# A change to a kernel

A Trainium2 kernel in raw Bass. Each change is traced through the code before it is run; then its result is given, and at the end why.

## The inputs

From the reference program:

~~~python
kernel_name = 'mk_audio_tower_d2_tok_audfeat256_r4_43ecfc'
~~~

The reference program's inputs, by name, type and shape:

~~~text
x: float32 [32, 750, 64]
L0_tok_score_proj: float32 [64, 1]
L0_attn_ln_gamma: float32 [64]
L0_attn_ln_beta: float32 [64]
L0_attn_Wq: float32 [64, 64]
L0_attn_bq: float32 [64]
L0_attn_Wk: float32 [64, 64]
L0_attn_bk: float32 [64]
L0_attn_Wv: float32 [64, 64]
L0_attn_bv: float32 [64]
L0_attn_Wpos: float32 [64, 64]
L0_attn_u_bias: float32 [4, 16]
L0_attn_v_bias: float32 [4, 16]
L0_attn_Wout: float32 [64, 64]
L0_attn_bout: float32 [64]
L0_ffn_gate_w: float32 [64, 8]
L0_ffn_gate_b: float32 [8]
L0_ffn_W1: float32 [8, 64, 128]
L0_ffn_b1: float32 [8, 128]
L0_ffn_W2: float32 [8, 128, 64]
L0_ffn_b2: float32 [8, 64]
L1_attn_x_r: float32 [8, 2048, 64]
L1_attn_y: float32 [8, 2048, 64]
L1_attn_W_in: float32 [64, 64]
L1_attn_b_in: float32 [64]
L1_attn_W_slice: float32 [8, 64]
L1_attn_b_slice: float32 [64]
L1_attn_temperature: float32 [1, 8, 1, 1]
L1_attn_W_q: float32 [8, 8]
L1_attn_b_q: float32 [8]
L1_attn_W_k: float32 [8, 8]
L1_attn_b_k: float32 [8]
L1_attn_W_v: float32 [8, 8]
L1_attn_b_v: float32 [8]
L1_attn_W_out: float32 [64, 64]
L1_attn_b_out: float32 [64]
L1_ffn_hl_w: float32 [4, 16, 64]
L1_ffn_hl_b: float32 [4, 16]
L1_ffn_wq: float32 [4, 4, 16, 16]
L1_ffn_wk: float32 [4, 16, 16]
L1_ffn_wv: float32 [4, 16, 16]
L1_ffn_gate_w: float32 [4, 4, 64]
L1_ffn_gate_b: float32 [4, 4]
L1_ffn_ln_g: float32 [16]
L1_ffn_ln_b: float32 [16]
L1_ffn_fc1_w: float32 [16, 16]
L1_ffn_fc1_b: float32 [16]
L1_ffn_fc2_w: float32 [16, 16]
L1_ffn_fc2_b: float32 [16]
L1_ffn_fnorm_g: float32 [16]
L1_ffn_fnorm_b: float32 [16]
L1_ffn_fgate_w: float32 [4, 64]
~~~

## The kernel

This version passes the check below. Parts that the changes do not touch are left out, as marked.

~~~python
from contextlib import ExitStack
import numpy as np
import concourse.bass as bass
from concourse import mybir
F32 = mybir.dt.float32
BF16 = mybir.dt.bfloat16
ALU = mybir.AluOpType
ACT = mybir.ActivationFunctionType
AX = mybir.AxisListType.X
NB = 32
N_IN = 750
S = N_IN // 2
D = 64
TP = 125
CI = N_IN // TP
NT = S // TP
H0, DH = 4, 16
NE, DE = 8, 128
HS, DS, G = 8, 8, 64
PS = HS // 2
DS1 = DS + 1
# ... lines 22 to 28 left out
class Pack:
    def __init__(self):
        self.parts, self.at, self.width = [], {}, 0
    def add(self, name, array):
        array = np.asarray(array)
        rows, shape = array.shape[0], array.shape[1:]
        cols = int(np.prod(shape))
        self.at[name] = (rows, self.width, shape)
        self.parts.append(array.reshape(rows, cols))
        self.width += cols
    def build(self, dtype):
        out = np.zeros((128, self.width), dtype)
        at = 0
        for part in self.parts:
            out[:part.shape[0], at:at + part.shape[1]] = part
            at += part.shape[1]
        return out
    def view(self, tile, name):
        rows, at, shape = self.at[name]
        v = tile[0:rows, at:at + int(np.prod(shape))]
# ... lines 49 to 53 left out
def shape_constants():
    f, b = Pack(), Pack()
    f.add("ident", np.eye(128))
# ... lines 57 to 72 left out
    last = np.zeros((TP, NT, H0))
# ... lines 74 to 95 left out
    b.add("earlier", np.tile(np.tril(np.ones((NE, NE)), -1).reshape(1, NE * NE), (TP, 1)))
    f.add("slice_block", np.kron(np.eye(HS), np.full((DS1, DS1), 1 / np.sqrt(np.float64(DS)))))
    own_pair = np.zeros((HS * DS1, PS, G))
    for h in range(HS):
        own_pair[h * DS1:(h + 1) * DS1, h // 2] = 1.0
# ... lines 101 to 110 left out
def weight_layout(w):
    k = Pack()
    z = lambda *s: np.zeros(s, np.float32)
    def over(matrix, *rows):
        out = z(96, matrix.shape[1])
        out[:matrix.shape[0]] = matrix
        for n, r in enumerate(rows):
            out[matrix.shape[0] + n] = r
        return out
    g = {n[len("L0_attn_"):]: v for n, v in w.items() if n.startswith("L0_attn_")}
    k.add("score_w", np.broadcast_to(w["L0_tok_score_proj"].reshape(1, D), (TP, D)))
    k.add("gamma", g["ln_gamma"].reshape(D, 1))
    k.add("beta", g["ln_beta"].reshape(D, 1))
    wq = over(g["Wq"], g["bq"], g["u_bias"].reshape(D))
    wk = over(g["Wk"], g["bk"])
    wv = over(g["Wv"], g["bv"])
    cq, ck = z(96, 2, 128), z(96, 2, 128)
    for h in range(H0):
        at = 64 if h % 2 == 0 else 0
        cq[:, h // 2, at:at + DH] = wq[:, h * DH:(h + 1) * DH]
        ck[:, h // 2, at:at + DH] = wk[:, h * DH:(h + 1) * DH]
# ... lines 132 to 134 left out
    va[:, :, :DH] = wv.reshape(96, H0, DH)
    va[D, :, DH] = 1.0
    k.add("wq_tok", wq)
    k.add("wv_aug", va.reshape(96, 128))
    k.add("wkv_next", np.concatenate([wk, wv], 1))
    k.add("wout", over(g["Wout"], g["bout"]))
    qT = z(DH, H0, 66)
    qT[:, :, :D] = g["Wq"].reshape(D, H0, DH).transpose(2, 1, 0)
    qT[:, :, D] = g["bq"].reshape(H0, DH).T
    qT[:, :, D + 1] = g["v_bias"].T
    posT = g["Wpos"].reshape(D, H0, DH).transpose(2, 1, 0)
# ... lines 146 to 148 left out
    k.add("gate_w", over(m["gate_w"], m["gate_b"]))
# ... lines 150 to 156 left out
    k.add("w_in", over(a["W_in"], a["b_in"]))
    inT = z(DS1, HS, D + 1)
    inT[:DS, :, :D] = a["W_in"].reshape(D, HS, DS).transpose(2, 1, 0)
    inT[:DS, :, D] = a["b_in"].reshape(HS, DS).T
    inT[DS, :, D] = 1.0
    k.add("w_inT", inT)
    k.add("w_slice", np.concatenate([a["W_slice"], a["b_slice"][None, :]]))
    k.add("temperature", np.broadcast_to(a["temperature"].reshape(1, HS), (96, HS)))
    k.add("wq_sT", np.tile(np.concatenate([a["W_q"], a["b_q"][None, :]]).T, (1, HS)))
    k.add("wk_sT", np.tile(np.concatenate([a["W_k"], a["b_k"][None, :]]).T, (1, HS)))
    wv9 = np.concatenate([a["W_v"], a["b_v"][None, :]])
    bdv = z(HS * DS1, PS, DS)
# ... lines 169 to 175 stand in the diff
    wide = z(96, HE, 32)
    wide[:, :, :DH2] = sx.reshape(96, HE, DH2)
    wide[D, :, DH2] = 1.0
    k.add("w_sx_wide", wide.reshape(96, 128))
    k.add("w_sxT", np.concatenate([l["hl_w"].reshape(D, D), l["hl_b"].reshape(D, 1)], 1))
    heads = z(D, 4, HE, 2, DH2)
    for n in range(HE):
# ... lines 183 to 187 left out
    k.add("w_heads", heads.reshape(D, 4, 128))
# ... lines 189 to 193 left out
    k.add("gate_b2", np.broadcast_to(l["gate_b"].reshape(1, QE), (TP, QE)))
    for name in ("ln_g", "ln_b", "fnorm_g", "fnorm_b"):
        k.add(name, np.broadcast_to(l[name].reshape(1, DH2), (TP, DH2)))
    for name in ("fc1", "fc2"):
# ... lines 198 to 200 left out
        k.add(name, over(block, np.tile(l[name + "_b"], HE)))
    k.add("fgate", l["fgate_w"].T)
    k.add("wposT_swap", posT.reshape(DH, H0, D // 2, 2)[..., ::-1].reshape(DH, H0, D))
# ... lines 204 to 206 left out
        self.sem, self.base, self.n = sem, 0, 0
    def up(self, instruction):
        instruction.then_inc(self.sem, 1)
        self.n += 1
    def wait(self, eng):
        eng.wait_ge(self.sem, self.base + self.n)
    def link(self, eng, instruction):
        self.up(instruction)
        self.wait(eng)
def wait(eng, sem, value):
    if not isinstance(value, int) or value > 0:
        eng.wait_ge(sem, value)
# ... lines 219 to 237 left out
def alive(b, n):
    return not isinstance(b, int) or 0 <= b < n
class Core:
    def __init__(self, nc, ctx, packs, nb):
        self.nc, self.nb = nc, nb
        fpack, bpack, wpack = packs
        self.sb = lambda name, shape, dt=F32: ctx.enter_context(nc.sbuf_tensor(name, shape, dt))
        self.sem = lambda name: nc.alloc_semaphore(name=name)
# ... lines 246 to 248 left out
        self.F = lambda name: fpack.view(self.fc, name)
        self.B = lambda name: bpack.view(self.bc, name)
        self.W = lambda name: wpack.view(self.wc, name)
        self.bank = ctx.enter_context(nc.psum_tensor("psum", [128, 8, 512], F32))
        self.h = self.sb("h_all", [TP, nb, NT * D])
        self.half = self.sb("minus_half", [TP, 4 * NT])
def score_tokens(k, x_dram, fpack_dram, bpack_dram, wpack_dram, s_dram, t):
    nc, nb = k.nc, k.nb
# ... lines 257 to 265 left out
    W, F = k.W, k.F
    with ExitStack() as ctx:
# ... lines 268 to 287 left out
        def _(dve):
            own = Tally(dve_own)
            nc.vector.memset(k.half[:], -0.5).then_inc(half_set, 1)
            own.link(dve, nc.vector.memset(t.xT[:], 0.0))
            own.up(nc.vector.memset(t.xT[D:D + 2], 1.0))
# ... lines 293 to 303 left out
            w = W("score_w").rearrange("p (o f) -> p o f", o=1).to_broadcast((TP, chunk, D))
# ... lines 305 to 324 left out
            for par in range(2):
                for h in range(H0):
                    at = 0 if h % 2 == 0 else D
# ... lines 328 to 336 left out
        def _(pe):
# ... lines 338 to 345 left out
            for n, (a, e) in enumerate(groups):
                nc.tensor.transpose(k.bank[0:e - a, n, 0:TP], t.score[:, a:e],
                                    F("ident")[0:TP, 0:TP]).then_inc(s_turned, 1)
class SelectAttend:
    def __init__(self, k, ctx):
        nb = k.nb
        sb = lambda name, shape, dt=F32: ctx.enter_context(k.nc.sbuf_tensor(name, shape, dt))
# ... lines 353 to 366 left out
        self.xT = sb("xT", [96, 2, S + 1])
# ... lines 368 to 388 left out
def select_attend(k, t, x_dram, s_dram):
    nc, nb, F, B, W, bank = k.nc, k.nb, k.F, k.B, k.W, k.bank
    sem = lambda n: k.sem("a_" + n)
    row_loaded, x_loaded, ranked, hot_ready, gathered, h_copied = map(sem, ("row_loaded", "x_loaded", "ranked", "hot", "gathered", "h_copied"))
    var_ready, rstd_ready, xn_ready, x_turned, xT_ready = map(sem, ("var", "rstd", "xn", "x_turned", "xT"))
# ... lines 394 to 396 left out
    m_ready, m_free, e_ready, e_done, pv_done = map(sem, ("m_ready", "m_free", "e_ready", "e_done", "pv_done"))
    neg_ready, neg_turned, maxT_ready, snext_ready, enext_ready = map(sem, ("neg", "neg_turned", "maxT", "snext", "enext"))
    cT_ready, ctx_turned, tok_ready, ctx_ready, ctxT_turned, ctxT_ready, out_ready, out_added = map(
        sem, ("cT", "c_turned", "tok", "ctx", "ctx_turned", "ctxT", "out", "out_added"))
    own_dve, own_act, own_pool, own_pe, own_sp = map(sem, ("own_dve", "own_act", "own_pool", "own_pe", "own_sp"))
# ... lines 402 to 409 left out
    with nc.Block() as block:
# ... lines 411 to 425 left out
        def _(pe):
            def project(b, par, third):
                xT = t.xT[:, par, :]
# ... lines 429 to 452 left out
            def scores_for_exp(b, par, n):
# ... lines 454 to 467 left out
                nc.tensor.matmul(out[:, 4 * TP - w:4 * TP], B("ident_b")[0:TP, 0:TP], B("m_up_k")[:, 2 * TP - w:],
                                 start=False, stop=True, skip_group_check=True).then_inc(e_ready, 1)
            def scores_for_max(b, par, n):
# ... lines 471 to 484 left out
                nc.tensor.matmul(out[:, c0:c0 + w], B("ident_b")[0:TP, 0:TP], B("m_up_q")[:, 0:w],
                                 start=False, stop=True, skip_group_check=True).then_inc(m_ready, 1)
            def weigh_values(b, par, n):
# ... lines 488 to 491 left out
                for part, q0, c0, cols in k_unit(jt):
                    last = nc.tensor.matmul(bank[32 * h:32 * h + 32, 3, q0:q0 + cols],
                                            t.v_aug[:, par, jt, 32 * h:32 * h + 32], t.E[:, n % 4, c0:c0 + cols],
                                            start=(jt == 0 and part == 0), stop=(jt == NT - 1 and part == 1),
                                            skip_group_check=True)
# ... lines 497 to 509 left out
            def project_out(b):
                pe.wait_ge(ctxT_ready, b + 1)
                for it in range(NT):
                    last = nc.tensor.matmul(bank[0:TP, 3, it * D:(it + 1) * D], t.ctxT[:, it * TP:(it + 1) * TP],
                                            W("wout"), start=True, stop=True)
                last.then_inc(out_ready, 1)
            def turn_max(b):
                pe.wait_ge(neg_ready, b + 1)
                pe.wait_ge(pa_free, min(5 * b + 9, 5 * nb) if isinstance(b, int) else b * 5 + 9)
# ... lines 519 to 538 left out
            def step(r, par):
                b1, b2, b3 = r - 1, r - 2, r - 3
# ... lines 541 to 563 left out
        def _(dve):
# ... lines 565 to 622 left out
            def divide(b, par):
                dve.wait_ge(enext_ready, b + 1)
                e = t.e_next[:, par, :]
                wide = lambda v: v.rearrange("p (a o) -> p a o", o=1).to_broadcast((TP, NT * H0, DH))
                own.up(nc.vector.tensor_tensor(t.e_v[:], t.v_next[:, par].rearrange("p a (h d) -> p (a h) d", h=H0),
                                               wide(e), ALU.mult))
                own.wait(dve)
                dve.wait_ge(ctx_turned, b + 1)
                c = bank[0:TP, 3, 0:NT * 128].rearrange("p (a d) -> p a d", d=32)
                den = flat3(t.den[:])
                own.link(dve, nc.vector.tensor_tensor(den, c[:, :, DH], e, ALU.add))
                own.up(nc.vector.reciprocal(den, den))
                wait(dve, ctxT_turned, b)
                own.link(dve, nc.vector.tensor_tensor(t.e_v[:], c[:, :, 0:DH], t.e_v[:], ALU.add))
                for it in range(NT):
                    heads = slice(it * H0, (it + 1) * H0)
                    last = nc.vector.tensor_tensor(t.ctx[:, it, 0:D].rearrange("p (h d) -> p h d", h=H0), t.e_v[:, heads, :],
                                                   den[:, heads].rearrange("p (h o) -> p h o", o=1)
                                                   .to_broadcast((TP, H0, DH)), ALU.mult)
                last.then_inc(ctx_ready, 1)
# ... lines 643 to 666 left out
            def step(r, par):
                b1, b2, b3 = r - 1, r - 2, r - 3
# ... lines 669 to 693 left out
        def _(act):
            def projections(b, par, third):
# ... lines 696 to 698 left out
                if third < 2:
                    for i in range(2):
                        act.wait_ge(pa_ready, n + 2 * third + i + 1)
                        for h in (2 * third, 2 * third + 1):
                            at = D if h % 2 == 0 else 0
# ... lines 704 to 713 left out
                nc.scalar.copy(flat3(t.v_aug[:, par]), bank[0:TP, 2, 0:NT * 128]).then_inc(pa_free, 1)
# ... lines 715 to 719 left out
            def keep_context(b):
                act.wait_ge(pv_done, (b + 1) * NU)
                wait(act, ctx_turned, b)
                nc.scalar.copy(t.cT[:], bank[:, 3, 0:S]).then_inc(cT_ready, 1)
            def keep_divided(b):
                act.wait_ge(ctxT_turned, b + 1)
                wait(act, out_ready, b)
                nc.scalar.copy(t.ctxT[0:D, :], bank[0:D, 3, 0:S]).then_inc(ctxT_ready, 1)
            def keep_max(b, par):
                act.wait_ge(neg_turned, b + 1)
                wait(act, e_ready, (b - 1) * NU)
                nc.scalar.copy(t.maxT[:, par, :], bank[0:96, 2, 0:S]).then_inc(maxT_ready, 1)
# ... lines 732 to 736 left out
            def receive(b, par):
                act.wait_ge(x_turned, b + 1)
                wait(act, pv_ready, (b - 1) * 6)
                nc.scalar.activation(t.xT[0:D, par, 0:S], bank[0:D, 0, 0:S], ACT.Identity, bias=W("beta"),
                                     scale=W("gamma")).then_inc(xT_ready, 1)
            def step(r, par):
                b1, b2, b3 = r - 1, r - 2, r - 3
# ... lines 744 to 762 left out
        def _(pool):
            own = Tally(own_pool)
            def rotations(b, par):
                wait(pool, e_ready, (b - 1) * NU)
                for p in range(2):
                    pool.wait_ge(pv_free, b * 6 + 2 * p + 2)
                    for h in (2 * p, 2 * p + 1):
                        at = 0 if h % 2 == 0 else D
# ... lines 771 to 786 left out
class Norm:
    def __init__(self, k, ctx, phase, bank=0, slots=2):
        nc = k.nc
        self.bank = k.bank[:, bank]
        sb = lambda name, shape, dt=F32: ctx.enter_context(nc.sbuf_tensor(phase + name, shape, dt))
        sem = lambda n: k.sem(phase + n)
# ... lines 793 to 795 left out
        self.rstd, self.xn, self.xT = sb("rstd", [TP, NT]), sb("xn", [TP, NT, 128]), sb("xT", [96, slots, S])
# ... lines 797 to 808 left out
        for it in range(NT):
# ... lines 810 to 813 left out
        for it in range(NT):
            last = nc.vector.bn_aggr(self.mv[:, it, :], self.stats[:, it, :])
        last.then_inc(self.var, 1)
    def take_root(self, pool, b):
        nc = self.k.nc
        pool.wait_ge(self.var, b + 1)
        nc.gpsimd.tensor_tensor(self.rstd[:], self.mv[:, :, 1], self.k.F("eps")[:, 0:NT], ALU.add).then_inc(self.root_own, 1)
# ... lines 821 to 827 left out
        for it in range(NT):
# ... lines 829 to 834 left out
        for it in range(NT):
# ... lines 836 to 838 left out
    def keep(self, act, b, par, users):
# ... lines 840 to 843 left out
        nc.scalar.copy(self.xT[0:D, par, :], self.bank[0:D, 0:S]).then_inc(self.kept, 1)
def experts(k):
    nc, nb, F, B, W, bank = k.nc, k.nb, k.F, k.B, k.W, k.bank
    with ExitStack() as ctx:
        sb = lambda name, shape, dt=F32: ctx.enter_context(nc.sbuf_tensor("x_" + name, shape, dt))
        sem = lambda n: k.sem("x_" + n)
        norm = Norm(k, ctx, "xn_", slots=3)
# ... lines 851 to 860 left out
        hid_ready, gelu_done, spread, weighed, down = map(sem, ("hid", "gelu", "spread", "weighed", "down"))
        y_kept, out_ready, added, own_dve = map(sem, ("y_kept", "out", "added", "own_dve"))
        own_x = [Tally(sem("own" + n)) for n in ("pe", "act", "pool")]
# ... lines 864 to 866 left out
        def _(pe):
            pe.wait_ge(cleared, 1)
            def up(b, par, e):
                n = b * NE + e
                if e == 0:
                    pe.wait_ge(cw_kept, b + 1)
                wait(pe, gelu_done, n - 1)
                nc.tensor.matmul(bank[:, 2 + e % 2, 0:S], W("w1")[:, e, :], norm.xT[:, par, :], start=True,
                                 stop=True).then_inc(hid_ready, 1)
                wait(pe, weighed, n - 1)
                nc.tensor.matmul(bank[:, 4 + e % 2, 0:S], B("pick_expert")[:, e, :], partsT[:, par, :], start=True,
                                 stop=True).then_inc(spread, 1)
            def go_down(b, e):
# ... lines 880 to 883 left out
                at = D * (e % 2)
                nc.tensor.matmul(bank[at:at + D, 6, 0:S], W("w2")[:, e, :], hidw[:, e % 2, :], start=e < 2,
                                 stop=e >= NE - 2, skip_group_check=True).then_inc(down, 1)
# ... lines 887 to 899 left out
            def finish(b, slot):
                par = (slot - 2) % 3
                pe.wait_ge(y_kept, b + 1)
                wait(pe, added, b)
# ... lines 904 to 910 left out
            def step(r, par):
                b1, b2 = r - 1, r - 2
                for e in range(NE):
# ... lines 914 to 923 left out
                    if alive(b1, nb) and e == 7:
                        pe.wait_ge(norm.kept, min(r + 1, nb) if isinstance(r, int) else r + 1)
# ... lines 926 to 931 left out
        def _(act):
# ... lines 933 to 937 left out
            def keep_weights(b, par):
                act.wait_ge(cw_turned, b + 1)
                wait(act, spread, (b - 2) * NE)
                nc.scalar.copy(partsT[0:3 * NE, par, :], bank[0:3 * NE, 0, 0:S])
                wait(act, out_ready, b - 2)
                nc.scalar.copy(partsTf[:, par, :], bank[0:3 * NE, 0, 0:S]).then_inc(cw_kept, 1)
            def step(r, par):
# ... lines 945 to 952 left out
                if alive(b2, nb):
                    act.wait_ge(down, b2 * NE + NE)
                    wait(act, out_ready, b2)
                    nc.scalar.copy(yT[:], bank[:, 6, 0:S]).then_inc(y_kept, 1)
            rounds(act, step, 2, own_x[1], nb, 3)
        @block.vector
        def _(dve):
            own = Tally(own_dve)
# ... lines 961 to 970 left out
            over_e = lambda a: a.rearrange("p (t o) -> p t o", o=1).to_broadcast((TP, NT, NE))
# ... lines 972 to 978 left out
            def choose(b, third):
                if third == 0:
                    dve.wait_ge(exp_ready, b + 1)
                    own.link(dve, nc.vector.tensor_reduce(total[:], v3(prob[:]), AX, ALU.add))
                    own.link(dve, nc.vector.reciprocal(total[:], total[:]))
                    own.link(dve, nc.vector.tensor_tensor(v3(prob[:]), v3(prob[:]), over_e(total[:]), ALU.mult))
                    other = prob[:].rearrange("p (t o e) -> p t o e", t=NT, o=1).to_broadcast((TP, NT, NE, NE))
                    mine = prob[:].rearrange("p (t e o) -> p t e o", t=NT, o=1).to_broadcast((TP, NT, NE, NE))
                    own.up(nc.vector.tensor_tensor(same[:], other, mine, ALU.is_equal))
                    own.up(nc.vector.tensor_tensor(ahead[:], other, mine, ALU.is_gt))
                if third == 1:
                    own.wait(dve)
                    early = B("earlier").rearrange("p (o e) -> p o e", o=1).to_broadcast((TP, NT, NE * NE))
# ... lines 992 to 1005 left out
            def step(r, par):
                b1, b2, b3 = r - 1, r - 2, r - 3
                if alive(r, nb):
                    norm.start(dve, r)
                for e in range(NE):
# ... lines 1011 to 1018 left out
                    if alive(b3, nb) and e == 1:
                        add(b3)
            def add(b):
                dve.wait_ge(out_ready, b + 1)
                h = one(k.h, b)
                nc.vector.tensor_tensor(h, h, bank[0:TP, 7, 0:NT * D], ALU.add).then_inc(added, 1)
            rounds(dve, step, 3, own, nb, 3)
        @block.gpsimd
        def _(pool):
            def step(r, par):
                if alive(r, nb):
# ... lines 1030 to 1032 left out
                    nc.gpsimd.tensor_tensor(prob[:], F("euler"), shifted[:], ALU.pow).then_inc(exp_ready, 1)
            rounds(pool, step, 2, own_x[2], nb)
def slices(k):
    nc, nb, F, B, W, bank = k.nc, k.nb, k.F, k.B, k.W, k.bank
    R = HS * DS1
    with ExitStack() as ctx:
        sb = lambda name, shape, dt=F32: ctx.enter_context(nc.sbuf_tensor("s_" + name, shape, dt))
        sem = lambda n: k.sem("s_" + n)
        norm = Norm(k, ctx, "sn_")
# ... lines 1042 to 1053 stand in the diff
            sem, ("e", "e_turned", "eT", "summed", "tin", "slices"))
        tok_ready, tok_turned, tokT_ready, keys_ready, kqv_ready, kq_kept, s_ready = map(
# ... lines 1056 to 1063 stand in the diff
        @block.tensor
        def _(pe):
            for h in range(HS):
                nc.tensor.matmul(bank[0:D + 1, 6, h * G:(h + 1) * G], W("w_inT")[:, h, :], W("w_slice"),
                                 start=True, stop=True)
            nc.tensor.matmul(bank[0:R, 7, 0:R], W("wq_sT"), W("wk_sT"), start=True, stop=True).then_inc(folded, 1)
            pe.wait_ge(set_up, 1)
            pe.wait_ge(folded_kept, 1)
            def logits(b, par):
                pe.wait_ge(norm.kept, b + 1)
                wait(pe, tok_ready, b)
                for it in range(NT):
                    last = nc.tensor.matmul(bank[0:TP, 1, it * D:(it + 1) * D], tile(norm.xT, par, it), W("w_in"),
# ... lines 1077 to 1079 left out
                for it in range(NT):
                    nc.tensor.matmul(bank[0:TP, 2 + it, :], tile(norm.xT, par, it), WL[:], start=True,
                                     stop=True).then_inc(l_ready, 1)
            def turn_weights(b, p):
                pe.wait_ge(e_done, b + 1)
                wait(pe, eT_done, b * PS + p - 1)
                for it in range(NT):
                    last = nc.tensor.transpose(bank[:, 6 + p % 2, it * TP:(it + 1) * TP], E[:, it, p * 128:(p + 1) * 128],
                                               F("ident")[0:TP, 0:TP])
                last.then_inc(g_ready, 1)
            def gather_slices(b):
                pe.wait_ge(tin_ready, b + 1)
                flat = tin[:].rearrange("p (t h) d -> p t (h d)", t=NT)
                for p in range(PS):
                    for it in range(NT):
                        last = nc.tensor.matmul(bank[:, 1, p * 2 * DS1:(p + 1) * 2 * DS1],
                                                E[:, it, p * 128:(p + 1) * 128],
                                                flat[:, it, p * 2 * DS1:(p + 1) * 2 * DS1],
                                                start=it == 0, stop=it == NT - 1)
                last.then_inc(sl_ready, 1)
            def turn_tokens(b):
                pe.wait_ge(tok_ready, b + 1)
                wait(pe, OB_ready, b)
                nc.tensor.transpose(bank[:, 5, 0:128], tok[:], F("ident")).then_inc(tok_turned, 1)
            def project(b):
                pe.wait_ge(tokT_ready, b + 1)
                nc.tensor.matmul(bank[0:R, 5, 0:128], MB[:], tokT[:], start=True, stop=True)
                nc.tensor.matmul(bank[:, 5, 128:128 + PS * DS], tokT[:], W("wv_s"), start=True,
                                 stop=True).then_inc(kqv_ready, 1)
            def scores(b):
                pe.wait_ge(kq_kept, b + 1)
                pe.wait_ge(keys_ready, b + 1)
                nc.tensor.matmul(bank[:, 5, 0:PS * G], kq[:], keys[:].rearrange("p a g -> p (a g)"), start=True,
                                 stop=True).then_inc(s_ready, 1)
            def turn_attention(b):
                pe.wait_ge(eA_done, b + 1)
                for p in range(PS):
                    last = nc.tensor.transpose(bank[:, 5, p * 128:(p + 1) * 128], EA[:, p, :], F("ident"))
                last.then_inc(eA_turned, 1)
            def attend(b):
                pe.wait_ge(eAT_kept, b + 1)
                for p in range(PS):
                    last = nc.tensor.matmul(bank[:, 5, p * DS:(p + 1) * DS], EAT[:, p * 128:(p + 1) * 128],
                                            vals[:, p * DS:(p + 1) * DS], start=True, stop=True)
# ... lines 1124 to 1151 stand in the diff
                if one_:
                    logits(b1, 1 - par)
# ... lines 1154 to 1164 stand in the diff
                if two:
                    turn_attention(b2)
                if one_:
                    turn_weights(b1, 2)
                    turn_weights(b1, 3)
# ... lines 1170 to 1178 stand in the diff
        def _(act):
            def exps(b):
                act.wait_ge(sh_ready, (b + 1) * NT)
                wait(act, sl_ready, b)
                nc.scalar.activation(E[:], shifted[:], ACT.Exp).then_inc(e_done, 1)
            def keep_weights(b, par, p):
                act.wait_ge(g_ready, b * PS + p + 1)
                wait(act, out_ready, b - 1)
                nc.scalar.copy(ET[:, par, p, :], bank[:, 6 + p % 2, 0:S]).then_inc(eT_done, 1)
            def keep_projected(b):
                act.wait_ge(kqv_ready, b + 1)
                wait(act, o_ready, b)
                nc.scalar.copy(kq[:], bank[0:R, 5, 0:128])
                nc.scalar.copy(vals[:], bank[:, 5, 128:128 + PS * DS]).then_inc(kq_kept, 1)
            def attention_exps(b):
                act.wait_ge(shA_ready, b + 1)
                wait(act, OB_ready, b)
                for hh in range(2):
                    rows = slice(hh * G, (hh + 1) * G)
                    last = nc.scalar.activation(EA[rows, :, rows], shA[rows], ACT.Exp)
                last.then_inc(eA_done, 1)
            def step(r, par):
                b1, b2, b3 = r - 1, r - 2, r - 3
# ... lines 1202 to 1211 stand in the diff
                    exps(b1)
                    keep_weights(b1, 1 - par, 0)
                    keep_weights(b1, 1 - par, 1)
                if two:
                    act.wait_ge(eA_turned, b2 + 1)
                    wait(act, o_ready, b2)
                    nc.scalar.copy(EAT[:], bank[:, 5, :]).then_inc(eAT_kept, 1)
# ... lines 1219 to 1224 stand in the diff
        @block.vector
        def _(dve):
# ... lines 1227 to 1238 stand in the diff
                own.up(nc.vector.memset(owned[hh * G:(hh + 1) * G, :, at:at + 1], 1.0))
            own.link(dve, nc.vector.reciprocal(rtemp[:], W("temperature")))
            dve.wait_ge(folded, 1)
            own.up(nc.vector.tensor_tensor(WL[0:D + 1].rearrange("p (h g) -> p h g", h=HS),
                                           bank[0:D + 1, 6, :].rearrange("p (h g) -> p h g", h=HS),
                                           rtemp[0:D + 1].rearrange("p (h o) -> p h o", o=1)
                                           .to_broadcast((D + 1, HS, G)), ALU.mult))
            nc.vector.tensor_tensor(MB[:], bank[0:R, 7, 0:R], F("slice_block"), ALU.mult).then_inc(folded_kept, 1)
            nc.vector.memset(norm.carry[:], 0.0).then_inc(set_up, 1)
            def less_max(b, it):
                by_head = lambda v: v.rearrange("p (h g) -> p h g", h=HS)
                own_top = top[:, it * HS:(it + 1) * HS]
                dve.wait_ge(l_ready, b * NT + it + 1)
                own.link(dve, nc.vector.tensor_reduce(own_top, by_head(bank[0:TP, 2 + it, :]), AX, ALU.max))
                wait(dve, e_done, b)
# ... lines 1254 to 1270 stand in the diff
                sl = bank[:, 1, 0:R].rearrange("p (a e) -> p a e", a=PS)
                for hh in range(2):
                    rows = slice(hh * G, (hh + 1) * G)
                    last = nc.vector.tensor_scalar(rnorm[rows, :], sl[rows, :, hh * DS1 + DS], 1e-5, None, ALU.add)
                own.link(dve, last)
                own.link(dve, nc.vector.reciprocal(rnorm[:], rnorm[:]))
                for hh in range(2):
                    rows, cols = slice(hh * G, (hh + 1) * G), slice(hh * DS1, hh * DS1 + DS)
                    last = nc.vector.tensor_tensor(owned[rows, :, cols], sl[rows, :, cols],
                                                   rnorm[rows, :].rearrange("p (a o) -> p a o", o=1)
                                                   .to_broadcast((G, PS, DS)), ALU.mult)
                last.then_inc(tok_ready, 1)
            def turned_tokens(b):
# ... lines 1284 to 1291 left out
                nc.vector.tensor_tensor(keys[:], F("own_pair"), bothT[:].rearrange("p (o g) -> p o g", o=1)
                                        .to_broadcast((R, PS, G)), ALU.mult).then_inc(keys_ready, 1)
            def shift(b):
                dve.wait_ge(s_ready, b + 1)
                sc = bank[:, 5, 0:PS * G].rearrange("p (a g) -> p a g", a=PS)
                own.link(dve, nc.vector.tensor_reduce(topA[:], sc, AX, ALU.max))
                wait(dve, eA_done, b)
                nc.vector.tensor_tensor(shA[:], sc, topA[:].rearrange("p (a o) -> p a o", o=1)
                                        .to_broadcast((128, PS, G)), ALU.subtract).then_inc(shA_ready, 1)
            def attended(b):
                dve.wait_ge(eA_done, b + 1)
                own.link(dve, nc.vector.tensor_reduce(sumA[:], EA[:], AX, ALU.add))
                own.link(dve, nc.vector.reciprocal(sumA[:], sumA[:]))
                dve.wait_ge(o_ready, b + 1)
                wait(dve, out_ready, b)
                o = bank[:, 5, 0:PS * DS].rearrange("p (a d) -> p a d", a=PS)
                for hh in range(2):
                    rows = slice(hh * G, (hh + 1) * G)
                    last = nc.vector.tensor_tensor(OB[rows, :, hh * DS:(hh + 1) * DS], o[rows],
                                                   sumA[rows, :].rearrange("p (a o) -> p a o", o=1)
                                                   .to_broadcast((G, PS, DS)), ALU.mult)
# ... lines 1313 to 1326 stand in the diff
                nc.vector.tensor_tensor(h, h, bank[0:TP, 0, 0:NT * D], ALU.add).then_inc(added, 1)
            def step(r, par):
                b1, b2, b3 = r - 1, r - 2, r - 3
                one_, two, three = alive(b1, nb), alive(b2, nb), alive(b3, nb)
                if two:
                    slice_tokens(b2)
                if three:
                    out(b3, 1 - par)
# ... lines 1335 to 1338 left out
                    less_max(b1, 1)
                if two:
                    shift(b2)
                if one_:
                    less_max(b1, 2)
                if three:
                    add(b3)
# ... lines 1346 to 1352 stand in the diff
                    attended(b2)
            rounds(dve, step, 3, own, nb)
        @block.gpsimd
        def _(pool):
            def step(r, par):
                if alive(r, nb):
                    norm.take_root(pool, r)
            rounds(pool, step, 3, own_x[2], nb)
def first_heads(k, res):
    nc, W, bank = k.nc, k.W, k.bank
    with ExitStack() as ctx:
        norm = Norm(k, ctx, "f_")
        ready, read, own_dve = k.sem("f_ready"), k.sem("f_read"), k.sem("f_own_dve")
        block = ctx.enter_context(nc.Block())
        @block.vector
        def _(dve):
            norm.clear(dve, Tally(own_dve))
            for b in range(HE):
# ... lines 1371 to 1373 left out
                nc.vector.tensor_copy(res[:, :, b * DH2:(b + 1) * DH2],
# ... lines 1375 to 1380 left out
        def _(pe):
            for b in range(HE):
# ... lines 1383 to 1385 left out
                for it in range(NT):
                    last = nc.tensor.matmul(bank[0:TP, 1, it * DH2:(it + 1) * DH2],
                                            norm.xT[:, b % 2, it * TP:(it + 1) * TP],
                                            W("w_sx")[:, b * DH2:(b + 1) * DH2], start=True, stop=True)
# ... lines 1390 to 1394 left out
def query_experts(k, res, qk_dram, out):
    nc, nb, F, B, W, bank = k.nc, k.nb, k.F, k.B, k.W, k.bank
# ... lines 1397 to 1403 left out
    with ExitStack() as ctx:
        sb = lambda name, shape, dt=F32: ctx.enter_context(nc.sbuf_tensor("qe_" + name, shape, dt))
        sem = lambda n: k.sem("q_" + n)
        norm = Norm(k, ctx, "qn_", 1)
# ... lines 1408 to 1429 left out
        folded, set_up, p_ready, nz_ready, nz_done, v_kept = map(sem, ("folded", "set_up", "p", "nz", "nz_done", "v_kept"))
        hi_done, rest_ready, parts_done, parts_stored, stacked = map(sem, ("hi", "rest", "parts", "parts_stored", "stacked"))
        m_ready, m_read, neg_ready, neg_turned, maxT_kept = map(sem, ("m", "m_read", "neg", "neg_turned", "maxT"))
        max_stacked = sem("max_stacked")
        e_ready, e_done, v_done, c_kept = map(sem, ("e", "e_done", "v_done", "c_kept"))
        sel_ready, sel_read, g_ready, gex_done, sq_ready, sq_done, vs_ready, root_done = map(
            sem, ("sel", "sel_read", "g", "gex", "c", "sq", "vs", "root"))
        fx_ready, fx_turned, fxT_kept, h1_ready, r1_done, h1T_ready, h2_ready = map(
            sem, ("fx", "fx_turned", "fxT", "h1", "r1", "h1T", "h2"))
        fo_ready, fo_turned, foT_kept, fl_ready, fs_ready, fex_done, h_ready, stored = map(
            sem, ("fo", "fo_turned", "foT", "fl", "fs", "fex", "h", "stored"))
        own_dve, own_pool = sem("own_dve"), sem("own_pool")
        own_x = [Tally(sem("own" + n)) for n in ("pe", "act", "sp")]
# ... lines 1443 to 1473 left out
        def _(pe):
            for e in range(NP + 1):
                last = nc.tensor.matmul(bank[0:D + 1, 4, e * 128:(e + 1) * 128], W("w_sxT"),
                                        W("w_heads")[:, e, :], start=True, stop=True)
            last.then_inc(folded, 1)
            pe.wait_ge(set_up, 1)
            def project(b, i):
                x = norm.xT[:, 0, :]
# ... lines 1482 to 1492 left out
                else:
                    pe.wait_ge(v_kept, b + 1)
                    nc.tensor.matmul(bank[:, 1, 0:S], W("w_sx_wide"), x, start=True, stop=True).then_inc(nz_ready, 1)
# ... lines 1496 to 1531 left out
            def turn_max(b):
                pe.wait_ge(neg_ready, b + 1)
                pe.wait_ge(nz_done, min(b + 2, nb) if isinstance(b, int) else b + 2)
# ... lines 1535 to 1538 left out
            def tail(b, n):
# ... lines 1540 to 1551 left out
                        last = nc.tensor.transpose(bank[:, 3, it * TP:(it + 1) * TP], fx[:, it, :], F("ident")[0:TP, 0:TP])
                    last.then_inc(fx_turned, 1)
                if n == 15:
                    pe.wait_ge(fxT_kept, b + 1)
                    nc.tensor.matmul(bank[0:D, 3, 0:S], W("fc1"), fxT[:], start=True, stop=True).then_inc(h1_ready, 1)
# ... lines 1557 to 1565 left out
                        last = nc.tensor.transpose(bank[:, 3, it * TP:(it + 1) * TP], fo[:, it, :], F("ident")[0:TP, 0:TP])
# ... lines 1567 to 1573 left out
            def step(r, par):
                b1, b2, b3 = r - 1, r - 2, r - 3
# ... lines 1576 to 1602 left out
        def _(act):
            def first_part(b, i):
# ... lines 1605 to 1607 left out
                nc.scalar.copy(parts[:, 0, i, :], bank[:, 1, 0:S]).then_inc(hi_done, 1)
            def keep_values(b, par):
                act.wait_ge(p_ready, (b + 1) * (NP + 1))
                wait(act, v_done, (b - 2) * NU)
                nc.scalar.copy(flat3(v_aug[:, par]), bank[0:TP, 1, 0:NT * 128]).then_inc(v_kept, 1)
# ... lines 1613 to 1618 left out
            def tail(b, n):
# ... lines 1620 to 1631 left out
                if n == 14:
                    act.wait_ge(fx_turned, b + 1)
                    wait(act, h1T_ready, b)
                    nc.scalar.copy(fxT[0:D, :], bank[0:D, 3, 0:S]).then_inc(fxT_kept, 1)
# ... lines 1636 to 1638 left out
                if n == 25:
                    act.wait_ge(fo_turned, b + 1)
                    wait(act, fl_ready, b)
                    nc.scalar.copy(foT[:], bank[0:D, 3, 0:S]).then_inc(foT_kept, 1)
# ... lines 1643 to 1645 left out
            def step(r, par):
                b1, b2, b3 = r - 1, r - 2, r - 3
                for n in range(NU + LAG):
                    if alive(b2, nb):
                        if n == 1:
                            act.wait_ge(neg_turned, b2 + 1)
                            wait(act, max_stacked, b2 * 16)
                            nc.scalar.copy(maxT[:], bank[0:QE, 1, 0:S]).then_inc(maxT_kept, 1)
# ... lines 1654 to 1670 left out
        def _(dve):
# ... lines 1672 to 1722 left out
            def tail(b, par, n):
# ... lines 1724 to 1731 left out
                if n == 4:
# ... lines 1733 to 1737 left out
                    nc.vector.tensor_tensor(heads, heads, gtop[:].rearrange("p (a o) -> p a o", o=1)
                                            .to_broadcast((TP, NT * HE, EE)), ALU.subtract).then_inc(g_ready, 1)
# ... lines 1740 to 1812 left out
            def step(r, par):
                b1, b2, b3 = r - 1, r - 2, r - 3
# ... lines 1815 to 1872 left out
def tower(nc, nb, x, fpack, bpack, wpack, packs, s_dram, qk_dram, out):
    with ExitStack() as ctx:
# ... lines 1875 to 1883 left out
        res = k.sb("first_heads", [TP, NT, D])
# ... lines 1885 to 1899 left out
    nb = x.shape[0]
# ... lines 1901 to 1906 left out
~~~

## The check

Each version is built for the chip and then run in the instruction-level simulator with its race detector on. The run must end, and the outputs must be finite and agree with the reference within bounds. A version can fail by a data race, a semaphore race, a deadlock, NaN or inf, wrong values, a read of memory that it has not written, or a refusal by the build. The simulator fills memory that was never written with NaN and refuses most reads of bytes that still belong to an earlier tile. The race detector takes semaphore waits and drains, with what follows from them, as order. Queue order serves between TensorE's matmuls and transposes, except in the row-tile case below; on another engine it does not order a compute instruction's write after an earlier compute instruction's read, whatever the distance. It also counts as data races, when nothing orders them, two engines on one PSUM bank and 32-partition quadrant, reads included; two matmuls from different row tiles of one tiling mode into one bank and quadrant; and two Pool instructions in which different Q7 cores both read or both write the same 16 partitions, the cores being counted from each operand's start partition. A wait on an engine's compute instruction covers its earlier compute instructions. Most reads of SBUF or PSUM bytes last written under another tensor's name are refused, padding included.

## Change 1, to the kernel above

~~~diff
--- before.py
+++ after.py
@@ -169,7 +169,10 @@
     for h in range(HS):
         bdv[h * DS1:(h + 1) * DS1, h // 2] = wv9
     k.add("wv_s", bdv.reshape(HS * DS1, PS * DS))
-    k.add("w_out_s", over(a["W_out"], a["b_out"]))
+    pairs = z(HS // 2, 32, D)
+    pairs[:, :2 * DS] = a["W_out"].reshape(HS // 2, 2 * DS, D)
+    k.add("w_out_s", pairs.reshape(128, D))
+    k.add("b_out_s", over(z(D, D), a["b_out"]))
     l = {n[len("L1_ffn_"):]: v for n, v in w.items() if n.startswith("L1_ffn_")}
     sx = over(l["hl_w"].reshape(D, D).T, l["hl_b"].reshape(D))
     k.add("w_sx", sx)
@@ -1042,12 +1045,12 @@
         WL, MB, rtemp = sb("WL", [96, HS * G]), sb("MB", [R, R]), sb("rtemp", [96, HS])
         top, shifted = sb("top", [TP, NT * HS]), sb("shifted", [TP, NT, HS * G])
         E, ET = sb("E", [TP, NT, HS * G]), sb("ET", [128, 2, PS, S])
-        rsum, sumv, tin = sb("rsum", [TP, 2, NT * HS]), sb("sum", [TP, NT * HS]), sb("tin", [TP, NT * HS, DS1])
+        rsum, sumv, tin = sb("rsum", [TP, NT * HS]), sb("sum", [TP, NT * HS]), sb("tin", [TP, NT * HS, DS1])
         rnorm, tok, tokT, bothT = sb("rnorm", [128, PS]), sb("tok", [128, 128]), sb("tokT", [R, 128]), sb("bothT", [R, G])
         keys, kq, vals = sb("keys", [R, PS, G]), sb("kq", [R, 128]), sb("vals", [128, PS * DS])
         topA, shA, EA, EAT = sb("topA", [128, PS]), sb("shA", [128, PS, G]), sb("EA", [128, PS, 128]), sb("EAT", [128, PS * 128])
-        sumA, OB = sb("sumA", [128, PS]), sb("OB", [128, PS, 2 * DS])
-        att, attT = sb("att", [TP, NT, 128]), sb("attT", [96, S])
+        sumA, OB = sb("sumA", [128, PS]), sb("OB", [128, PS, 32])
+        rwide, rT, attT = sb("rwide", [TP, NT, 128]), sb("rT", [128, 2, S]), sb("attT", [128, S])
         set_up, folded, folded_kept = sem("set_up"), sem("folded"), sem("folded_kept")
         t_ready, l_ready, sh_ready = map(sem, ("t", "logits", "shifted"))
         e_done, g_ready, eT_done, summed, tin_ready, sl_ready = map(
@@ -1056,8 +1059,8 @@
             sem, ("tok", "tok_turned", "tokT", "keys", "kqv", "kq_kept", "scores"))
         shA_ready, eA_done, eA_turned, eAT_kept, o_ready, OB_ready, out_ready = map(
             sem, ("shA", "eA", "eA_turned", "eAT", "o", "OB", "out"))
-        att_ready, att_turned, attT_kept, res_ready, added, own_dve = map(
-            sem, ("att", "att_turned", "attT", "res", "added", "own_dve"))
+        rwide_ready, r_turned, rT_kept, att_ready, res_ready, added, own_dve = map(
+            sem, ("rwide", "r_turned", "rT", "att", "res", "added", "own_dve"))
         own_x = [Tally(sem("own" + n)) for n in ("pe", "act", "pool")]
         block = ctx.enter_context(nc.Block())
         tile = lambda v, par, it: v[:, par, it * TP:(it + 1) * TP]
@@ -1124,28 +1127,31 @@
                 last.then_inc(o_ready, 1)
             def spread(b, par):
                 pe.wait_ge(OB_ready, b + 1)
-                for it in range(NT):
-                    for p in range(PS):
-                        at = it * D + p * 2 * DS
-                        last = nc.tensor.matmul(bank[0:TP, 0, at:at + 2 * DS], ET[:, par, p, it * TP:(it + 1) * TP],
-                                                OB[:, p, :], start=True, stop=True)
+                for p in range(PS):
+                    last = nc.tensor.matmul(bank[32 * p:32 * p + 32, 0, 0:S], OB[:, p, :], ET[:, par, p, :], start=True,
+                                            stop=True, skip_group_check=True)
                 last.then_inc(out_ready, 1)
-            def turn_out(b):
+            def turn_sums(b):
+                pe.wait_ge(rwide_ready, b + 1)
+                wait(pe, added, b - 1)
+                for it in range(NT):
+                    last = nc.tensor.transpose(bank[:, 0, it * TP:(it + 1) * TP], rwide[:, it, :], F("ident")[0:TP, 0:TP])
+                last.then_inc(r_turned, 1)
+            def project_out(b):
                 pe.wait_ge(att_ready, b + 1)
                 for it in range(NT):
-                    last = nc.tensor.transpose(bank[:, 0, it * TP:(it + 1) * TP], att[:, it, :], F("ident")[0:TP, 0:TP])
-                last.then_inc(att_turned, 1)
-            def project_out(b):
-                pe.wait_ge(attT_kept, b + 1)
-                for it in range(NT):
-                    last = nc.tensor.matmul(bank[0:TP, 0, it * D:(it + 1) * D], attT[:, it * TP:(it + 1) * TP],
-                                            W("w_out_s"), start=True, stop=True)
+                    out = bank[0:TP, 0, it * D:(it + 1) * D]
+                    nc.tensor.matmul(out, attT[:, it * TP:(it + 1) * TP], W("w_out_s"), start=True, stop=False,
+                                     skip_group_check=True)
+                    last = nc.tensor.matmul(out, norm.xT[D:D + 1, 0, it * TP:(it + 1) * TP], W("b_out_s")[D:D + 1, :],
+                                            start=False, stop=True, skip_group_check=True)
                 last.then_inc(res_ready, 1)
             def step(r, par):
                 b1, b2, b3 = r - 1, r - 2, r - 3
                 one_, two, three = alive(b1, nb), alive(b2, nb), alive(b3, nb)
                 if three:
                     pe.wait_ge(norm.kept, min(r, nb) if isinstance(r, int) else r)
+                    pe.wait_ge(rT_kept, min(r - 1, nb) if isinstance(r, int) else r - 1)
                     spread(b3, 1 - par)
                 if two:
                     turn_tokens(b2)
@@ -1154,11 +1160,9 @@
                 if two:
                     project(b2)
                 if three:
-                    turn_out(b3)
+                    project_out(b3)
                 if two:
                     scores(b2)
-                if three:
-                    project_out(b3)
                 if one_:
                     turn_weights(b1, 0)
                     turn_weights(b1, 1)
@@ -1170,9 +1174,10 @@
                 if two:
                     attend(b2)
                 if one_:
+                    turn_sums(b1)
                     gather_slices(b1)
                 if alive(r, nb):
-                    wait(pe, added, r - 2)
+                    wait(pe, rT_kept, r)
                     norm.turn(pe, r)
             rounds(pe, step, 3, own_x[0], nb)
         @block.scalar
@@ -1202,10 +1207,6 @@
                 one_, two, three = alive(b1, nb), alive(b2, nb), alive(b3, nb)
                 if two:
                     keep_projected(b2)
-                if three:
-                    act.wait_ge(att_turned, b3 + 1)
-                    wait(act, res_ready, b3)
-                    nc.scalar.copy(attT[0:D, :], bank[0:D, 0, 0:S]).then_inc(attT_kept, 1)
                 if two:
                     attention_exps(b2)
                 if one_:
@@ -1219,6 +1220,9 @@
                 if one_:
                     keep_weights(b1, 1 - par, 2)
                     keep_weights(b1, 1 - par, 3)
+                    act.wait_ge(r_turned, b1 + 1)
+                    wait(act, att_ready, b1 - 1)
+                    nc.scalar.copy(rT[:, 1 - par, :], bank[:, 0, 0:S]).then_inc(rT_kept, 1)
                 if alive(r, nb):
                     norm.keep(act, r, par, [(l_ready, (r - 1) * NT)])
             rounds(act, step, 3, own_x[1], nb)
@@ -1227,12 +1231,11 @@
             own = Tally(own_dve)
             norm.clear(dve, own)
             own.up(nc.vector.memset(WL[:], 0.0))
-            own.up(nc.vector.memset(att[:], 0.0))
+            own.up(nc.vector.memset(rwide[:], 0.0))
             own.up(nc.vector.memset(EA[:], 0.0))
             own.up(nc.vector.memset(OB[:], 0.0))
             own.up(nc.vector.memset(tok[:], 0.0))
-            own.link(dve, nc.vector.memset(attT[:], 0.0))
-            own.up(nc.vector.memset(attT[D:D + 1], 1.0))
+            own.wait(dve)
             owned = tok[:, 0:R].rearrange("p (a e) -> p a e", a=PS)
             for hh in range(2):
                 at = hh * DS1 + DS
@@ -1254,17 +1257,24 @@
                 nc.vector.tensor_tensor(by_head(shifted[:, it, :]), by_head(bank[0:TP, 2 + it, :]),
                                         own_top.rearrange("p (h o) -> p h o", o=1).to_broadcast((TP, HS, G)),
                                         ALU.subtract).then_inc(sh_ready, 1)
-            def divide(b, par):
+            def divide(b):
                 dve.wait_ge(e_done, b + 1)
                 own.link(dve, nc.vector.tensor_reduce(sumv[:], E[:].rearrange("p t (h g) -> p (t h) g", h=HS), AX, ALU.add))
-                wait(dve, att_ready, b - 1)
-                own.link(dve, nc.vector.reciprocal(rsum[:, par, :], sumv[:]))
-                r = rsum[:, par, :].rearrange("p (a o) -> p a o", o=1)
+                wait(dve, rwide_ready, b)
+                own.link(dve, nc.vector.reciprocal(rsum[:], sumv[:]))
+                r = rsum[:].rearrange("p (a o) -> p a o", o=1)
                 dve.wait_ge(t_ready, b + 1)
                 wait(dve, sl_ready, b)
                 nc.vector.tensor_tensor(tin[:, :, 0:DS], bank[0:TP, 1, 0:NT * D].rearrange("p (a d) -> p a d", d=DS),
                                         r.to_broadcast((TP, NT * HS, DS)), ALU.mult)
                 nc.vector.tensor_copy(tin[:, :, DS:DS1], r).then_inc(tin_ready, 1)
+                wait(dve, r_turned, b)
+                for it in range(NT):
+                    last = nc.vector.tensor_copy(
+                        rwide[:, it, :].rearrange("p (q c) -> p q c", q=PS)[:, :, 0:2 * DS].rearrange("p q (h d) -> p q h d", h=2),
+                        rsum[:, it * HS:(it + 1) * HS].rearrange("p (q h o) -> p q h o", q=PS, o=1)
+                        .to_broadcast((TP, PS, 2, DS)))
+                last.then_inc(rwide_ready, 1)
             def slice_tokens(b):
                 dve.wait_ge(sl_ready, b + 1)
                 wait(dve, tok_turned, b)
@@ -1313,14 +1323,9 @@
                 last.then_inc(OB_ready, 1)
             def out(b, par):
                 dve.wait_ge(out_ready, b + 1)
-                wait(dve, att_turned, b)
-                for it in range(NT):
-                    last = nc.vector.tensor_tensor(
-                        att[:, it, 0:D].rearrange("p (h d) -> p h d", h=HS),
-                        bank[0:TP, 0, it * D:(it + 1) * D].rearrange("p (h d) -> p h d", h=HS),
-                        rsum[:, par, it * HS:(it + 1) * HS].rearrange("p (h o) -> p h o", o=1)
-                        .to_broadcast((TP, HS, DS)), ALU.mult)
-                last.then_inc(att_ready, 1)
+                dve.wait_ge(rT_kept, b + 1)
+                wait(dve, res_ready, b)
+                nc.vector.tensor_tensor(attT[:], bank[:, 0, 0:S], rT[:, par, :], ALU.mult).then_inc(att_ready, 1)
             def add(b):
                 dve.wait_ge(res_ready, b + 1)
                 h = one(k.h, b)
@@ -1346,7 +1351,7 @@
                 if alive(r, nb):
                     norm.start(dve, r)
                 if one_:
-                    divide(b1, 1 - par)
+                    divide(b1)
                 if alive(r, nb):
                     norm.apply(dve, r)
                 if two:
~~~

### Trace

1. The diff, hunk by hunk.
- Weights: `w_out_s` becomes 128 rows in four 32-row blocks. `b_out_s` is new, 96 rows, with the bias in row 64.
- Buffers: `rsum` drops to one slot, `OB` widens to [128,4,32], and `att` is removed. `rwide` and `rT` (two slots) appear, and `attT` becomes [128,375].
- Semaphores: `rwide_ready`, `r_turned` and `rT_kept` replace `att_turned` and `attT_kept`.
- PE: `spread` writes four column tiles of bank 0. `turn_sums` is new, `turn_out` goes, and `project_out` gains a bias matmul. The waits before `spread` and `norm.turn` change.
- ACT: the `attT` copy goes and an `rT` copy comes.
- DVE: the memsets, `divide` and `out` change.

2. Layout of the weights. `pairs` is [4,32,64] and rows 0..15 of each block take `W_out.reshape(4,16,64)`, so row 32p+8h+d holds head 2p+h. `OB[:, p, hh*DS:(hh+1)*DS]` fills columns 0..15, and 16..31 stay zero from `memset(OB[:], 0.0)`. The `rwide` copy views 128 as q=4, c=32, takes 0:16 and splits it into h=2, d=8. Its source is 8 values as q=4, h=2, o=1, broadcast to (125,4,2,8). The shapes agree and head 2q+h lands in block q. Columns 16..31 of each block are zero from the `rwide` memset. `attT` rows 16..31 of each block are then 0 times 0 against zero weight rows, so no NaN enters.

3. Operands of `spread`. The lhsT `OB[:, p, :]` is [128,32], the rhs `ET[:,par,p,:]` is [128,375], and the output is partitions 32p..32p+31 of bank 0, 375 columns, 1500 bytes. By the Trainium skill's PSUM page, `first_mm` clears only the written quadrants of the bank, so the four starts do not disturb each other. All 128 rows are written before DVE reads `bank[:, 0, 0:S]`.

4. `project_out`. For it=0, K=128 with start=True writes columns 0..63 on 125 partitions; the K=1 matmul with start=False then finds the bits set and adds. For it=1, start=True clears the bank's bits, but the it=0 group is already complete. The last group, it=2, goes the same way. Both K=1 operands start at partition 64: `norm.xT[D:D+1, 0, ...]` and `W("b_out_s")[D:D+1, :]`. Is row 64 equal to one? `keep` writes only `xT[0:D]`, and `logits` uses `W("w_in")`, whose bias sits in row 64, from both slots. The row therefore has to be set in `norm.clear`, whose body is left out. PE waits `set_up`, which DVE raises after that call.

5. Does the K=1 matmul clash with the K=128 one as a different row tile? The K=1 matmul is a small tile at row 64, while the other uses the whole height, so they are not two row tiles of one tiling mode. The three bias matmuls share one row tile. The named hazard does not apply. The Trainium skill says matmuls complete in program order, which serves the accumulation. How the detector treats mixed modes is not shown, so a little risk stays.

6. Bank 0 in a middle round, r=5 (b1=4, b2=3, b3=2). PE waits `norm.kept`>=5 and `rT_kept`>=4, covering `keep(4)` and the `rT` copy of block 3. It then runs `spread(2)`. DVE `out(2)` reads bank 0 and raises `att_ready` to 3; `project_out(2)` waits for 3. `add(2)` raises `added` to 3, and `turn_sums(4)` waits `added`>=3. ACT copies after `r_turned`>=5 and raises `rT_kept` to 5; `norm.turn(5)` waits for 5. Every handover is ordered.

7. First rounds. At r=0, `wait(pe, rT_kept, 0)` is skipped and `norm.turn(0)` runs. At r=1, `logits(0)` waits `norm.kept`>=1 before `turn_sums(0)`, and `norm.turn(1)` waits `rT_kept`>=1. At r=2, `logits(1)` waits `kept`>=2. At r=3, `spread(0)` waits `kept`>=3 and `rT_kept`>=2.

8. Last rounds, nb=32. At r=34, `turn_sums` did not run in round 33, so what orders `spread(31)` after DVE's `add(30)`? `spread` waits `OB_ready`>=32, raised by `attended(31)` in round 33, which follows `add(30)` on DVE; a wait on an engine's compute instruction covers its earlier compute instructions. The `rT_kept` wait is min(33,32)=32, reached in round 32. ET of block 31 was copied on ACT before that increment. Both close.

9. Is one slot of `rsum` enough? `divide(b)` waits `rwide_ready`>=b before the reciprocal. That covers the previous block's three copies and the earlier `tin` copy. The reads of the new value follow `own.link`. `out` no longer reads `rsum`.

10. `rwide`, `rT` and `attT` reuse. `rwide` is rewritten after `r_turned`>=b, the transposes of block b-1. `rT[:, 1-par]` for b1=4 replaces block 2's slot after `att_ready`>=3, raised by `out(2)`. `out(2, 1-par)` reads that same slot after `rT_kept`>=3. `attT` is rewritten after `res_ready`>=b, and it is wholly written before each read. `OB` is still rewritten after `out_ready`>=b.

11. Can the new waits deadlock? PE `turn_sums(4)` needs DVE `divide(4)`, which needs `e_done` 5, `t_ready` 5, `sl_ready` 4 and `r_turned` 4; all come from earlier PE and ACT work. DVE `out(2)` needs `rT_kept`>=3, from an earlier round. ACT's `rT` copy stands before `norm.keep(5)`, and PE's `turn_sums(4)` stands before `norm.turn(5)`, so the queue orders agree. `project_out(2)` now precedes `scores(3)` but needs only `out(2)`, which waits on `out_ready` from the earlier `spread(2)`. No cycle appears.

12. Set-up. `own.wait(dve)` replaces the removed link, so the ones written into `tok` follow its zero fill, and the other memsets finish too. Space grows by 3000 (`rT`) + 256 (`OB`) - 96 (`rsum`) + 256 (`b_out_s`) bytes, about 3.4 KiB in this phase; the total cannot be formed. One more semaphore is used than before.

13. Weighing. No fault follows from the printed lines. The riskiest new access is the K=1 bias matmul at partition 64 accumulating onto a full-height matmul. It is closed by program-order completion and by the two not sharing a tiling mode. The riskiest removed guard, `added` before `norm.turn`, is carried by `wait(pe, added, b - 1)` in `turn_sums`, with the same value r-2. The forecast is a pass.

Verdict before the run: it passes the check (chance of passing: 80 in 100).

### Result

The version passed the check.

## Why change 1 passed

A near version failed with a data race:

~~~text
PsumBankConflict: PSUM bank conflict (core 0): PE WRITE(psum) and the earlier Activation READ(psum) both use PSUM bank 0, partitions 0-31, and nothing orders them: the earlier instruction is Activation instruction #1596 and engine PE is only synchronized with Activation instructions through #1593.
Prior Instruction I-7706 : ACT TensorCopy wait:S[s_att]>=30 out=[dt.float32@s_rT_set+375:[[750, 128], [1, 375]]] in=[dt.float32@psum_set:[[4096, 128], [1, 375]]]  update:S[s_rT]++1
[cut]
~~~

From that version to this one:

~~~diff
--- before.py
+++ after.py
@@ -1152,4 +1152,5 @@
                 if three:
                     pe.wait_ge(norm.kept, min(r, nb) if isinstance(r, int) else r)
+                    pe.wait_ge(rT_kept, min(r - 1, nb) if isinstance(r, int) else r - 1)
                     spread(b3, 1 - par)
                 if two:
~~~

PSUM bank 0 passes from ACT back to PE. In rounds with a new block, `wait(pe, rT_kept, r)` before `norm.turn` orders ACT's `rT` copy before PE's next write there. With nb=32 that line last runs at r=31.

At r=32, `turn_sums(31)` fills bank 0 and ACT copies it to `rT[:, 1 - par, :]`, slot 1, after `att_ready` reaches 30. The message shows this read: `wait:S[s_att]>=30` and `s_rT_set+375`. PE's next bank 0 write is `spread(30)` at r=33. It is likely the PE side, since partitions 0-31 are its p=0 output. `norm.kept` is capped at 32 there, and `keep` of block 31 precedes the copy. `OB_ready`>=31 comes from DVE, whose `out(29)` had waited only for `rT_kept`>=30. PE knew ACT only through #1593, not #1596.

The added line asks for `min(r - 1, nb)` = 32 at r=33, which is that copy's own increment. The deciding rule is in the task's check and in the message: two engines on one bank and quadrant, reads included, need an order. The Trainium skill's PSUM page says such an overlap raises `PSUM_COLLISION` on the chip, with mostly wrong data for readers. A chip run of either version: not run.

The trace in hindsight. The forecast was right. Step 6 showed the middle-round handovers, and step 8 evaluated the deciding wait, but only at r=34, where the copy is already two rounds old. The exposed round r=33, where `spread(30)` follows the `rT` copy of block 31, was not traced, and step 13 ranked the bias matmul riskiest instead. Step 12's "about 3.4 KiB" is false: 3000+256-96+256 = 3416 bytes, 3.34 KiB. Steps 4 and 5 rested on the left-out body of `norm.clear` and on a guess about mixed tiling modes. The pass settles that row 64 holds usable ones and that the detector accepts the K=1 and K=128 pair; for the chip the mixed-mode question stays open.

To carry over. When a pipelined loop hands a PSUM bank from a copy back to TensorE, check every drain round after the new-block stage stops (here the gap opened at r=33, the second), since the wait guarding that handover may stand only inside that stage.
